# A change to a kernel

A Trainium2 kernel in raw Bass. Each change is traced through the code before it is run; then its result is given, and at the end why.

## The inputs

From the reference program:

~~~python
kernel_name = 'mk_adj_preln_d1_adj_128_a03a24'
_drawn_inputs = setup_inputs
def setup_inputs(seed: int = 0):
    np.random.seed(seed)
    _w = jnp.asarray
    def _rec_inputs():
        import jax
        import jax.numpy as jnp
        _gk = jax.random.key(seed)
        x = -0.000929 + 1 * jax.random.normal(jax.random.fold_in(_gk, 1), (8192, 128), jnp.float32)
        _a = jax.random.bernoulli(jax.random.fold_in(_gk, 2), 0.000976562, (8192, 8192))
        _a = jnp.logical_or(_a, jnp.eye(8192, dtype=bool))
        _af = _a.astype(jnp.float32)
        _af = _af * jax.random.uniform(jax.random.fold_in(_gk, 3), (8192, 8192), jnp.float32, 0.05, 1e+09)
        adj = _af
        return x, adj
    x, adj = _rec_inputs()
    def _L0_gnn_setup():
        import jax, jax.numpy as jnp
        import numpy as np
        N, F_IN, F_OUT, H = (8192, 128, 128, 4)
        NEG = -1000000000.0
        key = jax.random.key(seed)
        k1, k2, k3, k4, k5 = jax.random.split(key, 5)
        x = jax.random.normal(k1, (N, F_IN), dtype=jnp.float32)
        edge = jax.random.uniform(k2, (N, N)) < 0.05
        mask = jnp.where(edge, 0.0, NEG).astype(jnp.float32)
        def xavier(k, shape, fan_in, fan_out):
            lim = float(np.sqrt(6.0 / (fan_in + fan_out)))
            return jax.random.uniform(k, shape, minval=-lim, maxval=lim, dtype=jnp.float32)
        W = xavier(k3, (H, F_IN, F_OUT), F_IN, F_OUT)
        a_src = xavier(k4, (H, F_OUT), F_OUT, 1)
        a_tgt = xavier(k5, (H, F_OUT), F_OUT, 1)
        return {'x': x, 'mask': mask, 'W': W, 'a_src': a_src, 'a_tgt': a_tgt}
    _L0_gnn_all = _L0_gnn_setup()
    _L0_gnn_in = {k: v for k, v in _L0_gnn_all.items() if k in ('W', 'a_src', 'a_tgt', )}
    del _L0_gnn_all
    return {
        "x": x,
        "adj": adj,
        "L0_gnn_W": _L0_gnn_in["W"],
        "L0_gnn_a_src": _L0_gnn_in["a_src"],
        "L0_gnn_a_tgt": _L0_gnn_in["a_tgt"],
    }
def setup_inputs(seed=0):
    import zlib
    import numpy as np
    out = dict(_drawn_inputs(seed))
    spreads = {}
    factors = {}
    for name, (base, spread) in spreads.items():
        noise = np.random.default_rng([zlib.crc32(name.encode()), seed]).standard_normal(out[name].shape)
        drawn = base * np.exp(spread * noise) if base else spread * noise
        out[name] = jnp.asarray(drawn.astype(out[name].dtype))
    for name, factor in factors.items():
        out[name] = (out[name] * factor).astype(out[name].dtype)
    return out
~~~

## The kernel

This version passes the check below. Parts that the changes do not touch are left out, as marked.

~~~python
from contextlib import ExitStack
import concourse.bass as bass
from concourse import mybir
P = 128
F32 = mybir.dt.float32
I32 = mybir.dt.int32
U32 = mybir.dt.uint32
ALU = mybir.AluOpType
ACT = mybir.ActivationFunctionType
AX = mybir.AxisListType
EPS = 1e-5
SLOPE = 0.2
KAPPA = 2.0 ** -5
GAP = 16.5 / KAPPA
UNDERFLOW = 105.0
ROUNDING = 2.0 ** -22
class Arena:
    def __init__(self, tensor, start=0):
        self.tensor, self.at = tensor, start
    def take(self, dims, dt=F32):
        words = 1
        for d in dims:
# ... lines 23 to 33 left out
def gat_kernel(nc, x, adj, W, a_src, a_tgt, out):
    N, F = x.shape
    H, _, O = W.shape
    NT = N // P
    CH = 8
    NC = NT // CH
    assert F == P and O == P and H * O == 512 and NT % (2 * CH) == 0
    with ExitStack() as ctx:
        def sb(name, shape, dt=F32):
            return ctx.enter_context(nc.sbuf_tensor(name, shape, dt))
        c = dict(N=N, F=F, H=H, O=O, NT=NT, CH=CH, NC=NC)
        c["w_sb"] = sb("w_sb", [P, H, O])
        c["wst"] = sb("wst", [P, 2 * H])
        c["ident"] = sb("ident", [P, P])
        c["ones"] = sb("ones", [P, P])
        c["mean"] = sb("mean", [P, NT])
        c["rstd"] = sb("rstd", [P, NT])
        c["nmr"] = sb("nmr", [P, NT])
        c["flag"] = sb("flag", [1, 1], I32)
        c["arena"] = sb("arena", [P, 52200])
# ... lines 54 to 57 left out
        c["psum"] = [ctx.enter_context(nc.psum_tensor(f"ps{b}", [P, 1024], F32)) for b in range(4)]
        peaked_path(nc, ctx, c, W, a_src, a_tgt)
        dense_path(nc, ctx, c)
def peaked_path(nc, ctx, c, W, a_src, a_tgt):
    N, F, H, O, NT = (c[k] for k in ("N", "F", "H", "O", "NT"))
    w_sb, wst, ident, ones, mean, rstd, nmr, flag = (
        c[k] for k in ("w_sb", "wst", "ident", "ones", "mean", "rstd", "nmr", "flag"))
    x_t, out_t, adj_r = (c[k] for k in ("x_t", "out_t", "adj_r"))
    NP = 4
    PT = NT // NP
    G = 8
    RT = NT // G
    RC = RT * P
    NQ = 3
    WIDE = NQ * P
    FULL = NT // NQ
    STRIPS = FULL + 1
    BODY = 3
    RING = 12
    AHEAD = RING - G
    LEAD = 3
    CHUNKS = NQ * G
    assert FULL * NQ + 1 == NT and FULL % BODY == 0 and BODY * G % RING == 0
    F1 = F + 1
    def sem(name):
        return ctx.enter_context(nc.semaphore(name))
    sums = nc.dram_tensor("sums", [N + P, F], F32).ap()
    sums_t = sums.rearrange("(t p) f -> p t f", p=P)
    sums_rows = sums.rearrange("(p t) f -> p (t f)", p=P)
    ZERO = (N + P) // P * F // 13
    A = Arena(c["arena"])
# ... lines 89 to 95 left out
    first = A.take([1])
    cert = A.take([BODY, NQ, G + 1])
    hist = A.take([NT, G + 1])
# ... lines 99 to 101 left out
    base = A.take([NQ])
# ... lines 103 to 108 left out
    zero = rows.rearrange("p i q f -> p (i q f)")[:, 0:ZERO]
# ... lines 110 to 112 left out
    wsq = A.take([2 * H])
    flag_f = A.take([1])
    half = A.take([NT])
    var = A.take([NT])
    B = Arena(c["arena"], S0 + (RING - 1) * RT * WIDE)
    a_bc = B.take([2, H, O])
    a_w = B.take([2, H, O])
    stats = B.take([NT, 6])
    assert B.at <= S0 + RING * RT * WIDE
    D = Arena(c["arena"], S0)
    BT = 4
# ... lines 124 to 138 left out
    s_w = sem("weights_landed")
    s_x = [sem(f"x{i}_landed") for i in range(NP)]
    s_ones = sem("ones_set")
    s_ident = sem("ident_set")
    s_zero = sem("zero_set")
    s_const = sem("constants_set")
    s_cleared = sem("sums_cleared")
    s_weight = sem("weights_of_columns")
    s_first = sem("least_weight_of_later")
    s_set = sem("setup_vector")
    s_sqrt = sem("setup_sqrt")
    s_stat = sem("layernorm_statistics")
    f_in = [sem(f"slot{n}_landed") for n in range(RING)]
    f_turn = sem("chunk_turned")
    f_exp = sem("chunk_exped")
    f_kept = sem("cert_kept")
    f_h = sem("h_tile")
# ... lines 156 to 159 left out
    f_nb = sem("bias_ready")
    f_up = sem("place_in_range")
# ... lines 162 to 171 left out
    f_added = sem("summands_added")
# ... lines 173 to 186 left out
    g_d = sem("check_vector")
    g_n = sem("check_norms")
    g_b = sem("check_turned")
    def number(g, i):
        return g * BODY + i
    def former_of(g, i):
        return (g, i - 1) if i else (g - 1, BODY - 1)
    def latter_of(g, i):
        return (g, i + 1) if i + 1 < BODY else (g + 1, 0)
    def known(g):
        return isinstance(g, int)
    def first_strip(g, i):
        return known(g) and number(g, i) == 0
    def last_strip(g, i):
        return known(g) and number(g, i) == FULL
    def subs(g, i):
        return 1 if last_strip(g, i) else NQ
    def strips_of(engine, body):
        for i in range(BODY):
            body(0, i)
        with engine.Fori(1, FULL // BODY - 1) as g:
            for i in range(BODY):
                body(g, i)
        for i in range(BODY):
            body(FULL // BODY - 1, i)
        body(FULL // BODY, 0)
    def slot(i, r):
        return (i * G + r) % RING
    def landed(g, i, r):
        return g * (16 * BODY * G // RING) + 16 * ((i * G + r) // RING + 1)
    def piece(i, r, nq):
        return ring[:, slot(i, r), 0:RT * nq * P].rearrange("p (t j) -> p t j", t=RT)
    def acc_of(nq):
        return acc[:, 0:RT * nq * P].rearrange("p (t j) -> p t j", t=RT)
    def order(nq):
        if nq == 1:
            return [(r, 0) for r in range(G)]
        return [(r, q) for q in range(nq) for r in range(LEAD)] + [(r, q) for r in range(LEAD, G) for q in range(nq)]
    def at(Q, n):
        return Q * CHUNKS + n
    def turned_before(Q, r):
        old = r - AHEAD if r >= AHEAD else r - AHEAD + G
        last = max(n for n, (rr, _) in enumerate(order(NQ)) if rr == old)
        return at(Q - (1 if r >= AHEAD else 2), last + 1)
    def added_before(engine, g, i):
        if not known(g) or number(g, i) > 1:
            engine.wait_ge(f_added, (number(g, i) - 1) * (NQ * 16))
    def tail_of(engine, body):
        with engine.Fori(0, G // 2 - 1) as kk:
            body(kk, True)
        body(G // 2 - 1, False)
    IDX_AT, SUM_AT, COPY_AT = 11, 16, 18
    NB = 2 * RT // BT
    STORED = 16 * (RT // BT)
    CHECKS = 20
    with nc.Block() as block:
        @block.sync
        def _(sp):
            sp.dma_start(w_sb[:, :, :], W.rearrange("h f o -> f h o")).then_inc(s_w, 16)
            sp.dma_start(a_bc[:, 0], a_src.partition_broadcast(P)).then_inc(s_w, 16)
            sp.dma_start(a_bc[:, 1], a_tgt.partition_broadcast(P)).then_inc(s_w, 16)
            for i in range(NP):
                sp.dma_start(h[:, i * PT:(i + 1) * PT, 0:F], x_t[:, i * PT:(i + 1) * PT, :]).then_inc(s_x[i], 16)
            sp.wait_ge(s_zero, 1)
            sp.dma_start(sums_rows, zero.unsqueeze(1).to_broadcast([P, 13, ZERO])).then_inc(s_cleared, 16)
            def strip(g, i):
                nq, Q = subs(g, i), number(g, i)
                for r in range(G):
                    if not (known(g) and Q * G + r < RING):
                        sp.wait_ge(f_turn, turned_before(Q, r))
                    elif slot(i, r) == RING - 1:
                        sp.wait_ge(s_set, 3)
                        sp.wait_ge(s_stat, 1)
                    cols = bass.ds(Q * WIDE, nq * P)
                    sp.dma_start(piece(i, r, nq), adj_r[r, :, :, cols]).then_inc(f_in[slot(i, r)], 16)
            strips_of(sp, strip)
            sp.wait_ge(f_turn, NT * G)
            for q in range(2):
                sp.dma_start(x_rows[:, q], x_t[:, q * RT:(q + 1) * RT, :]).then_inc(t_x[q], 16)
            sp.wait_ge(f_added, NT * 16)
            for k in range(G):
                sp.dma_start(agg[:, k * RT:(k + 1) * RT, :], sums_t[:, k * RT:(k + 1) * RT, :]).then_inc(t_agg[k], 16)
            def tail(kk, more):
                for q in range(2):
                    for b in range(RT // BT):
                        sp.wait_ge(t_o, (kk * 2 + q) * (RT // BT) + b + 1)
                        sp.dma_start(out_t[:, bass.ds((kk * 2 + q) * RT + b * BT, BT), :],
                                     osb[:, q, b * BT:(b + 1) * BT]).then_inc(t_out[q], 16)
                    if more:
                        sp.dma_start(x_rows[:, q], x_t[:, bass.ds((kk * 2 + q + 2) * RT, RT), :]).then_inc(t_x[q], 16)
            tail_of(sp, tail)
            for q in range(2):
                sp.wait_ge(t_out[q], STORED * (G // 2 + 1))
        @block.gpsimd
        def _(pool):
            pool.memset(zero, 0.0).then_inc(s_zero, 1)
            pool.memset(ones[:, :], 1.0).then_inc(s_ones, 1)
            pool.wait_ge(s_ones, 1)
            pool.affine_select(ident[:, :], ones[:, :], pattern=[[-1, P]], compare_op=ALU.is_equal,
                               fill=0.0, base=0, channel_multiplier=1).then_inc(s_ident, 1)
            pool.iota(place, [[1, RT], [RT, P]], 0, 0, allow_small_or_imprecise_dtypes=True)
            pool.iota(range_at, [[RC, G]], 0, 0, allow_small_or_imprecise_dtypes=True)
            pool.iota(first, [[0, 1]], -P // 2, 1, allow_small_or_imprecise_dtypes=True)
            pool.iota(dummy, [[0, 1]], N, 1, allow_small_or_imprecise_dtypes=True).then_inc(s_const, 1)
            pool.sem_inc(f_kept, BODY)
            pool.sem_inc(t_s1, 2)
            pool.sem_inc(t_out[0], STORED)
            pool.sem_inc(t_out[1], STORED)
            def former(g, i):
                nq, Q = subs(g, i), number(g, i)
                pool.wait_ge(f_exp, at(Q, nq * G) + 2)
                pool.tensor_copy(hist[:, bass.ds(Q * NQ, nq), :], cert[:, i, 0:nq, :]).then_inc(f_kept, 1)
                pool.wait_ge(f_rows, Q + 1)
                pool.wait_ge(f_target, Q + 1)
                for q in range(nq):
                    if not (first_strip(g, i) and q == 0):
                        pool.wait_ge(f_added, (Q * NQ + q) * 16)
                    pool.sem_inc(w_pool, 1)
                    pool.indirect_dma_start(sums, bass.IndirectOffsetOnAxis(target[:, i, q:q + 1], 0), rows[:, i, q, 0:F],
                                            None, compute_op=ALU.add).then_inc(f_added, 16)
            def strip(g, i):
                if not first_strip(g, i):
                    former(*former_of(g, i))
            pool.wait_ge(s_cleared, 16)
            strips_of(pool, strip)
            former(FULL // BODY, 0)
            def tail(kk, more):
                for b in range(NB):
                    n = kk * NB + b
                    pool.wait_ge(t_m, (n + 1) * (BT // 2) + 2)
                    pool.wait_ge(t_s1, n + 1)
                    pool.tensor_tensor(s2[:, b % 2], v[:, b, :, 0:2, :], v[:, b, :, 2:4, :], ALU.add).then_inc(t_s2, 1)
                    pool.wait_ge(t_s2, n + NB + 1)
                    pool.tensor_tensor(s1[:, b], s2[:, b % 2, :, 0, :], s2[:, b % 2, :, 1, :], ALU.add).then_inc(t_s1, 1)
            tail_of(pool, tail)
        @block.tensor
        def _(pe):
            def turn_maxima(g, i, q):
                nq, s = subs(g, i), number(g, i) * NQ + q
                pe.wait_ge(f_max, s + 1)
                if not (first_strip(g, i) and q == 0):
                    pe.wait_ge(f_up, s)
                for u in range(RT):
                    mm = pe.transpose(cells_ps[:, u * P:(u + 1) * P], acc_of(nq)[:, u, q * P:(q + 1) * P], ident[:, :])
                mm.then_inc(f_mt, 1)
            def turn_idx(g, i):
                pe.wait_ge(f_idx, number(g, i) + 1)
                for q in range(subs(g, i)):
                    mm = pe.transpose(idx_ps[:, q, :], idx[:, i, q:q + 1].to_broadcast([P, P]), ident[:, :])
                mm.then_inc(f_idt, 1)
            def sum_same(g, i):
                Q = number(g, i)
                pe.wait_ge(f_same, Q + 1)
                if not first_strip(g, i):
                    pe.wait_ge(f_rows, Q)
                for q in range(subs(g, i)):
                    mm = pe.matmul(sum_ps[:, q, :], same[:, q, :],
                                   h[:, bass.ds(Q * NQ + q, 1), :].rearrange("p t f -> p (t f)"),
                                   start=True, stop=True)
                mm.then_inc(f_sum, 1)
            def strip(g, i):
                nq, Q = subs(g, i), number(g, i)
                chunks = order(nq)
                turn_maxima(g, i, 0)
                for n, (r, q) in enumerate(chunks):
                    if nq > 1 and n % LEAD == 0 and 0 < n // LEAD < nq:
                        turn_maxima(g, i, n // LEAD)
                    pe.wait_ge(f_exp, at(Q, n) + 1)
                    if q == 0:
                        pe.wait_ge(f_in[slot(i, r)], landed(g, i, r))
                    for m in range(RT):
                        mm = pe.transpose(turned_ps[n % 2][:, m, :], piece(i, r, nq)[:, m, q * P:(q + 1) * P], ident[:, :])
                    mm.then_inc(f_turn, 1)
                    if not first_strip(g, i):
                        if n == min(IDX_AT, nq * G - 3):
                            turn_idx(*former_of(g, i))
                        if n == min(SUM_AT, nq * G - 1):
                            sum_same(*former_of(g, i))
            def turn_sums(k):
                pe.wait_ge(t_agg[k], 16)
                for m in range(RT):
                    mm = pe.transpose(agg_ps[k % 2][:, m * P:(m + 1) * P], agg[:, k * RT + m, :], ident[:, :])
                mm.then_inc(t_turn, 1)
            def tail(k):
                pe.wait_ge(t_stage, k + 1)
                for m in range(0, RT, 2):
                    pe.wait_ge(t_v, (k * RT + m) // 2 + 1)
                    for i in range(2):
                        mm = pe.matmul(proj_ps[m // 2 % 2][:, i * H * O:(i + 1) * H * O],
                                       stage[:, k % 2, (m + i) * P:(m + i + 1) * P],
                                       w_sb[:, :, :].rearrange("f h o -> f (h o)"), start=True, stop=True)
                    mm.then_inc(t_p, 1)
                if k + 2 < G:
                    turn_sums(k + 2)
            pe.wait_ge(s_ident, 1)
            pe.wait_ge(f_h, NT)
            strips_of(pe, strip)
            turn_idx(FULL // BODY, 0)
            sum_same(FULL // BODY, 0)
            pe.wait_ge(f_exp, NT * G + 2)
            pe.wait_ge(g_d, 1)
            pe.matmul(proj_ps[1][:, 512:512 + 2 * H], ones[:, :], wsq[:, :], start=True, stop=True).then_inc(g_n, 1)
            pe.wait_ge(g_d, CHECKS - 2)
            pe.transpose(proj_ps[1][0:1, 0:P], bad[:, 0:1], ident[:, :]).then_inc(g_b, 1)
            pe.wait_ge(f_rows, STRIPS)
            pe.wait_ge(f_target, STRIPS)
            turn_sums(0)
            turn_sums(1)
            pe.wait_ge(g_d, CHECKS)
            for k in range(G):
                tail(k)
        @block.scalar
        def _(act):
            def strip(g, i):
                nq, Q = subs(g, i), number(g, i)
                seen = set()
                for n, (r, q) in enumerate(order(nq)):
                    if q not in seen:
                        seen.add(q)
                        act.wait_ge(f_nb, Q * NQ + q + 1)
                    act.wait_ge(f_turn, at(Q, n) + 1)
                    act.activation(turned_ps[n % 2], turned_ps[n % 2], ACT.Exp, scale=KAPPA, bias=cert[:, i, q, G:G + 1],
                                   accum_out=cert[:, i, q, r:r + 1]).then_inc(f_exp, 1)
                    if not first_strip(g, i) and n == min(COPY_AT, nq * G - 1):
                        copy_sum(*former_of(g, i))
            def copy_sum(g, i):
                nq = subs(g, i)
                act.wait_ge(f_sum, number(g, i) + 1)
                added_before(act, g, i)
                act.copy(rows[:, i, 0:nq, :], sum_ps[:, 0:nq, :]).then_inc(f_rows, 1)
            def stage_sums(k, q):
                act.wait_ge(t_turn, k + 1)
                act.copy(stage[:, q, :], agg_ps[q][:, :]).then_inc(t_stage, 1)
            def tail(kk, more):
                for w in range(RT):
                    n = kk * RT + w
                    act.wait_ge(t_v, n + 3)
                    act.wait_ge(t_m, n + 1)
                    act.activation(e[:, w % 2], v[:, 2 * w // BT, 2 * w % BT:2 * w % BT + 2], ACT.Exp).then_inc(t_e, 1)
                    act.wait_ge(t_e, n + 1)
                    act.activation(e[:, w % 2], e[:, w % 2], ACT.Relu, scale=-1.0, bias=1.0).then_inc(t_u, 1)
                    if more and w % (RT // 2) == RT // 2 - 1:
                        stage_sums(kk * 2 + w // (RT // 2) + 2, w // (RT // 2))
            act.sem_inc(f_exp, 2)
            act.wait_ge(s_const, 1)
            act.activation(h[:, :, F], first.to_broadcast([P, NT]), ACT.Exp, scale=-1.0).then_inc(s_weight, 1)
            act.wait_ge(s_stat, 3)
            act.activation(half[:, :], var[:, :], ACT.Sqrt).then_inc(s_sqrt, 1)
            act.wait_ge(s_stat, 5)
            with act.Fori(0, NT) as t:
                tile = h[:, bass.ds(t, 1), 0:F].rearrange("p t f -> p (t f)")
                act.activation(tile, tile, ACT.Relu, scale=rstd[:, bass.ds(t, 1)],
                               bias=nmr[:, bass.ds(t, 1)]).then_inc(f_h, 1)
            strips_of(act, strip)
            copy_sum(FULL // BODY, 0)
            stage_sums(0, 0)
            stage_sums(1, 1)
            tail_of(act, tail)
        @block.vector
        def _(dve):
            def piece_max(g, i, r):
                nq, Q = subs(g, i), number(g, i)
                if r == 1:
                    dve.wait_ge(f_in[slot(i, 0)], landed(g, i, 0))
                    dve.wait_ge(f_in[slot(i, 1)], landed(g, i, 1))
                    dve.tensor_tensor(acc_of(nq), piece(i, 0, nq), piece(i, 1, nq), ALU.max).then_inc(f_acc, 1)
                else:
                    dve.wait_ge(f_in[slot(i, r)], landed(g, i, r))
                    dve.wait_ge(f_acc, Q * (G - 2) + r - 1)
                    dve.tensor_tensor(acc_of(nq), acc_of(nq), piece(i, r, nq), ALU.max).then_inc(f_acc, 1)
            def last_max(g, i, q):
                nq, Q = subs(g, i), number(g, i)
                cols = slice(q * P, (q + 1) * P)
                if q == 0:
                    dve.wait_ge(f_in[slot(i, G - 1)], landed(g, i, G - 1))
                    dve.wait_ge(f_acc, (Q + 1) * (G - 2))
                dve.tensor_tensor(acc_of(nq)[:, :, cols], acc_of(nq)[:, :, cols], piece(i, G - 1, nq)[:, :, cols],
                                  ALU.max).then_inc(f_max, 1)
            def column_max(g, i, q):
                Q = number(g, i)
                s = Q * NQ + q
                dve.wait_ge(f_mt, s + 1)
                dve.tensor_reduce(cmx[:, i, q:q + 1], cells_ps[:, :], AX.X, ALU.max).then_inc(f_mx, 1)
                if q == 0:
                    dve.wait_ge(f_kept, Q + 1)
                dve.wait_ge(f_mx, s + 1)
                dve.tensor_scalar(cert[:, i, q, G:G + 1], cmx[:, i, q:q + 1], -KAPPA, None, ALU.mult).then_inc(f_nb, 1)
                dve.scalar_tensor_tensor(cells_ps[:, :], cells_ps[:, :], cmx[:, i, q:q + 1], place,
                                         ALU.is_equal, ALU.mult, accum_out=in_range[:, i, q:q + 1]).then_inc(f_up, 1)
            def find_rows(g, i):
                nq, Q = subs(g, i), number(g, i)
                dve.wait_ge(f_exp, at(Q, nq * G) + 2)
                dve.scalar_tensor_tensor(junk[:, 0:nq, :], cert[:, i, 0:nq, 0:G], 0.5,
                                         range_at.unsqueeze(1).to_broadcast([P, nq, G]),
                                         ALU.is_ge, ALU.mult).then_inc(f_hit, 1)
                dve.wait_ge(f_hit, Q + 1)
                dve.tensor_reduce(base[:, 0:nq], junk[:, 0:nq, :], AX.X, ALU.add).then_inc(f_base, 1)
                dve.wait_ge(f_base, Q + 1)
                dve.wait_ge(f_up, Q * NQ + nq)
                dve.tensor_tensor(found[:, 0:nq], base[:, 0:nq], in_range[:, i, 0:nq], ALU.add).then_inc(f_found, 1)
                dve.wait_ge(f_found, Q + 1)
                dve.tensor_scalar(idx[:, i, 0:nq], found[:, 0:nq], N - 1.0, None, ALU.min).then_inc(f_idx, 1)
            def find_same(g, i):
                nq, Q = subs(g, i), number(g, i)
                dve.wait_ge(f_idt, Q + 1)
                if not first_strip(g, i):
                    dve.wait_ge(f_sum, Q)
                dve.tensor_tensor(same[:, 0:nq, :], idx_ps[:, 0:nq, :],
                                  idx[:, i, 0:nq].unsqueeze(2).to_broadcast([P, nq, P]), ALU.is_equal).then_inc(f_same, 1)
            def find_target(g, i):
                nq, Q = subs(g, i), number(g, i)
                dve.wait_ge(f_rows, Q + 1)
                dve.tensor_scalar(later[:, 0:nq], rows[:, i, 0:nq, F], first, dummy, ALU.is_ge, ALU.mult).then_inc(f_later, 1)
                added_before(dve, g, i)
                dve.wait_ge(f_later, Q + 1)
                dve.tensor_tensor(target[:, i, 0:nq], later[:, 0:nq], idx[:, i, 0:nq], ALU.max).then_inc(f_target, 1)
            def strip(g, i):
                nq = subs(g, i)
                after, before = latter_of(g, i), former_of(g, i)
                last_max(g, i, 0)
                for q in range(nq):
                    if q + 1 < nq:
                        last_max(g, i, q + 1)
                    column_max(g, i, q)
                if not last_strip(g, i):
                    piece_max(*after, 1)
                if not first_strip(g, i):
                    find_rows(*before)
                if not last_strip(g, i):
                    piece_max(*after, 2)
                if not first_strip(g, i):
                    find_same(*before)
                if not last_strip(g, i):
                    piece_max(*after, 3)
                    piece_max(*after, 4)
                if not first_strip(g, i):
                    find_target(*before)
                if not last_strip(g, i):
                    piece_max(*after, 5)
                    piece_max(*after, 6)
            def tail(kk, more, first=False):
                def elu(w):
                    dve.wait_ge(t_u, kk * RT + w + 1)
                    at = 2 * (w % RT)
                    tiles = v[:, at // BT, at % BT:at % BT + 2].rearrange("p t h o -> p (t h o)")
                    dve.scalar_tensor_tensor(tiles, e[:, w % 2].rearrange("p t h o -> p (t h o)"), -1.0, tiles,
                                             ALU.mult, ALU.max).then_inc(t_m, 1)
                def finish(m):
                    back = 1 if m < 0 else 0
                    b = m // BT + back * NB
                    q, at = b * BT // RT, b * BT % RT
                    dve.wait_ge(t_s1, (kk - back) * NB + b + 3)
                    dve.wait_ge(t_x[q], (kk - back + 1) * 16)
                    dve.wait_ge(t_out[q], (kk - back + 1) * STORED)
                    dve.scalar_tensor_tensor(osb[:, q, at:at + BT, :], s1[:, b], 1.0 / H,
                                             x_rows[:, q, at:at + BT, :], ALU.mult, ALU.add).then_inc(t_o, 1)
                for w in range(RT):
                    n = kk * RT + w
                    m = 2 * w
                    if m % BT == 0 and not (first and m < 3 * BT):
                        finish(m - 3 * BT)
                    dve.wait_ge(t_p, n + 1)
                    if m % BT == 0:
                        dve.wait_ge(t_s2, kk * NB + m // BT + 1)
                    dve.tensor_tensor(v[:, m // BT, m % BT:m % BT + 2],
                                      h[:, bass.ds(2 * n, 2), 0:F].unsqueeze(2).to_broadcast([P, 2, H, O]),
                                      proj_ps[w % 2].rearrange("p (t h o) -> p t h o", t=2, h=H), ALU.add).then_inc(t_v, 1)
                    if w > 1 or not first:
                        elu(w - 2)
                if not more:
                    elu(RT - 2)
                    elu(RT - 1)
                    for b in range(NB - 3, NB):
                        finish(b * BT)
            dve.sem_inc(t_v, 2)
            dve.sem_inc(t_m, 2)
            dve.sem_inc(t_s2, NB)
            for i in range(NP):
                dve.wait_ge(s_x[i], 16)
                for t in range(i * PT, (i + 1) * PT):
                    ins = dve.bn_stats(stats[:, t, :], h[:, t, 0:F])
            ins.then_inc(s_set, 1)
            dve.wait_ge(s_set, 1)
            me, qe, mo, qo = (stats[:, :, i] for i in (1, 2, 4, 5))
            dve.tensor_tensor(mean[:, :], me, mo, ALU.add)
            dve.tensor_tensor(half, me, mo, ALU.subtract)
            dve.tensor_tensor(var, qe, qo, ALU.add).then_inc(s_stat, 1)
            dve.wait_ge(s_stat, 1)
            dve.tensor_scalar(mean[:, :], mean[:, :], 0.5, None, ALU.mult)
            dve.tensor_scalar(var, var, 1.0 / F, EPS, ALU.mult, ALU.add)
            dve.scalar_tensor_tensor(half, half, 0.25, half, ALU.mult, ALU.mult).then_inc(s_stat, 1)
            dve.wait_ge(s_stat, 2)
            dve.tensor_tensor(var, var, half, ALU.add).then_inc(s_stat, 1)
            dve.wait_ge(s_const, 1)
            dve.wait_ge(s_weight, 1)
            dve.tensor_scalar(first, h[:, 0, F:F1], 2.5, None, ALU.mult).then_inc(s_first, 1)
            dve.wait_ge(s_w, 48)
            for k in range(2):
                ins = dve.tensor_tensor(a_w[:, k], w_sb[:, :, :], a_bc[:, k], ALU.mult)
            ins.then_inc(s_set, 1)
            dve.wait_ge(s_set, 2)
            dve.tensor_reduce(wst[:, :].rearrange("p (k h) -> p k h", k=2), a_w, AX.X, ALU.add).then_inc(s_set, 1)
            dve.wait_ge(s_set, 3)
            dve.tensor_tensor(wsq, wst[:, :], wst[:, :], ALU.mult).then_inc(g_d, 1)
            dve.wait_ge(s_sqrt, 1)
            dve.reciprocal(rstd[:, :], half).then_inc(s_stat, 1)
            dve.wait_ge(s_stat, 4)
            dve.scalar_tensor_tensor(nmr[:, :], mean[:, :], -1.0, rstd[:, :], ALU.mult, ALU.mult).then_inc(s_stat, 1)
            dve.wait_ge(s_first, 1)
            for r in range(1, G - 1):
                piece_max(0, 0, r)
            strips_of(dve, strip)
            find_rows(FULL // BODY, 0)
            find_same(FULL // BODY, 0)
            find_target(FULL // BODY, 0)
            dve.wait_ge(f_kept, STRIPS + BODY)
            lim, neg, nrm = small[:, 0:1], small[:, 1:2], small[:, 2:3]
            count = [1]
            def done(ins):
                ins.then_inc(g_d, 1)
                count[0] += 1
                dve.wait_ge(g_d, count[0])
            done(dve.tensor_reduce(tot, hist[:, :, 0:G], AX.X, ALU.add))
            done(dve.tensor_scalar(tot, tot, 1.0, None, ALU.not_equal))
# ... lines 611 to 634 left out
def dense_path(nc, ctx, c):
    N, H, O, NT, CH, NC = (c[k] for k in ("N", "H", "O", "NT", "CH", "NC"))
    w_sb, wst, ident, rstd, nmr, flag, x_t, out_t, adj_t = (
        c[k] for k in ("w_sb", "wst", "ident", "rstd", "nmr", "flag", "x_t", "out_t", "adj_t"))
    def sem(name):
        return ctx.enter_context(nc.semaphore(name))
    A = Arena(c["arena"])
# ... lines 642 to 691 left out
    COMB = 4
    FINAL = 4
    def dense(eng, program):
        go = eng.value_load(flag[0:1, 0:1], min_val=0, max_val=1)
        with eng.If(go > 0):
            program(eng)
    def dense_sync(sp):
        sp.dma_start(h, x_t).then_inc(d_h0, 16)
        sp.sem_inc(d_out, 16)
        with sp.Fori(0, NT) as j:
            with sp.Fori(0, NC // 2) as c:
                for b in range(2):
                    n = j * NC + c * 2 + b
                    sp.wait_ge(d_turn, n + 1)
                    sp.dma_start(nat[b].rearrange("p (c j) -> p c j", c=CH),
                                 adj_t[:, bass.ds((c * 2 + b) * CH, CH), bass.ds(j * P, P)]).then_inc(d_nat[b], 16)
        with sp.Fori(0, NT) as t:
            sp.wait_ge(d_fin, t + 1)
            sp.dma_start(xrow, x_t[:, t, :]).then_inc(d_x, 16)
            with sp.Fori(0, NC // 2) as g:
                for b in range(2):
                    n = t * NC + g * 2 + b + S1
                    sp.wait_ge(d_turn, n + 1)
                    sp.dma_start(nat[b], adj_t[:, t, bass.ds((g * 2 + b) * CH * P, CH * P)]).then_inc(d_nat[b], 16)
            sp.wait_ge(d_fin, t + 2)
            sp.dma_start(out_t[:, t, :], fin).then_inc(d_out, 16)
        sp.wait_ge(d_out, (NT + 1) * 16)
    def dense_tensor(pe):
        def turn_h(k):
            pe.wait_ge(d_hc, k + 1)
            pe.transpose(pH, hc, ident[:, :]).then_inc(d_hps, 1)
            pe.wait_ge(d_hT, k + 1)
        def spread_src():
            for hd in range(H):
                mm = pe.matmul(pW[:, hd, :], w_bc[:, hd, :], hT, start=True, stop=True, skip_group_check=True)
            return mm
        def turn_adj(n, b, cycle):
            pe.wait_ge(d_nat[b], (cycle + 1) * 16)
            pe.wait_ge(d_z, n + 1)
            for c in range(CH):
                mm = pe.transpose(pT[b][:, c, :], nat[b][:, c * P:(c + 1) * P], ident[:, :])
            mm.then_inc(d_turn, 1)
        pe.sem_inc(d_turn, 2)
        pe.wait_ge(d_wbc, 1)
        with pe.Fori(0, NT) as t:
            turn_h(t)
            spread_src()
            pe.matmul(pH[:, 0:2 * H], hT, wst[:, :], start=True, stop=True).then_inc(d_small, 1)
        with pe.Fori(0, NT) as j:
            with pe.Fori(0, NC // 2) as c:
# ... lines 742 to 763 left out
    def dense_scalar(act):
        def copy_h(k, t):
            act.copy(hc, h[:, t, :]).then_inc(d_hc, 1)
            act.wait_ge(d_hps, k + 1)
            act.copy(hT, pH).then_inc(d_hT, 1)
            act.wait_ge(d_small, k + 1)
# ... lines 770 to 774 left out
        with act.Fori(0, NT) as j:
            with act.Fori(0, NC) as c:
                n = j * NC + c
                act.wait_ge(d_s, n + 1)
                for hd in range(H):
                    ins = act.activation(z[:, hd], z[:, hd], ACT.Exp, bias=nsmax[:, c, hd:hd + 1],
                                         accum_out=csum[:, c, hd:hd + 1])
                ins.then_inc(d_zfree, 1)
            act.wait_ge(d_comb, j * COMB + 2)
            act.activation(nsmax, nsmax, ACT.Exp).then_inc(d_combe, 1)
# ... lines 785 to 882 left out
        def _(sp):
            dense(sp, dense_sync)
        @block.tensor
        def _(pe):
            dense(pe, dense_tensor)
        @block.scalar
        def _(act):
            dense(act, dense_scalar)
        @block.vector
        def _(dve):
            dense(dve, dense_vector)
_INS = ["x", "adj", "L0_gnn_W", "L0_gnn_a_src", "L0_gnn_a_tgt"]
def kernel(**inputs):
# ... lines 896 to 900 left out
    for name in _INS:
        a = np.ascontiguousarray(inputs[name])
        arrays[f"in_{name}"] = a
        args.append(nc.dram_tensor(f"in_{name}", a.shape, mybir.dt.from_np(a.dtype), kind="ExternalInput").ap())
    shape = inputs["x"].shape
    args.append(nc.dram_tensor("out", shape, F32, kind="ExternalOutput").ap())
# ... lines 907 to 910 left out
~~~

## The check

Each version is built for the chip and then run in the instruction-level simulator with its race detector on. The run must end, and the outputs must be finite and agree with the reference within bounds. A version can fail by a data race, a semaphore race, a deadlock, NaN or inf, wrong values, a read of memory that it has not written, or a refusal by the build. The simulator fills memory that was never written with NaN and refuses most reads of bytes that still belong to an earlier tile. The race detector takes semaphore waits and drains, with what follows from them, as order. Queue order serves between TensorE's matmuls and transposes, except in the row-tile case below; on another engine it does not order a compute instruction's write after an earlier compute instruction's read, whatever the distance. It also counts as data races, when nothing orders them, two engines on one PSUM bank and 32-partition quadrant, reads included; two matmuls from different row tiles of one tiling mode into one bank and quadrant; and two Pool instructions in which different Q7 cores both read or both write the same 16 partitions, the cores being counted from each operand's start partition. A wait on an engine's compute instruction covers its earlier compute instructions. Most reads of SBUF or PSUM bytes last written under another tensor's name are refused, padding included.

## Change 1, to the kernel above

~~~diff
--- before.py
+++ after.py
@@ -70,14 +70,15 @@
     RC = RT * P
     NQ = 3
     WIDE = NQ * P
-    FULL = NT // NQ
-    STRIPS = FULL + 1
     BODY = 3
+    WIDTHS = [1] + [NQ] * 20 + [2, 1]
+    STRIPS = len(WIDTHS)
+    LOOP_END = BODY * 6
     RING = 12
     AHEAD = RING - G
     LEAD = 3
-    CHUNKS = NQ * G
-    assert FULL * NQ + 1 == NT and FULL % BODY == 0 and BODY * G % RING == 0
+    assert sum(WIDTHS) == NT and BODY * G % RING == 0
+    assert all(n == NQ for n in WIDTHS[1:LOOP_END])
     F1 = F + 1
     def sem(name):
         return ctx.enter_context(nc.semaphore(name))
@@ -198,18 +199,19 @@
     def first_strip(g, i):
         return known(g) and number(g, i) == 0
     def last_strip(g, i):
-        return known(g) and number(g, i) == FULL
+        return known(g) and number(g, i) == STRIPS - 1
     def subs(g, i):
-        return 1 if last_strip(g, i) else NQ
+        return WIDTHS[number(g, i)] if known(g) else NQ
+    def sets_to(g, i):
+        return sum(WIDTHS[:number(g, i)]) if known(g) else number(g, i) * NQ - (NQ - WIDTHS[0])
     def strips_of(engine, body):
         for i in range(BODY):
             body(0, i)
-        with engine.Fori(1, FULL // BODY - 1) as g:
+        with engine.Fori(1, LOOP_END // BODY) as g:
             for i in range(BODY):
                 body(g, i)
-        for i in range(BODY):
-            body(FULL // BODY - 1, i)
-        body(FULL // BODY, 0)
+        for Q in range(LOOP_END, STRIPS):
+            body(Q // BODY, Q % BODY)
     def slot(i, r):
         return (i * G + r) % RING
     def landed(g, i, r):
@@ -222,20 +224,21 @@
         if nq == 1:
             return [(r, 0) for r in range(G)]
         return [(r, q) for q in range(nq) for r in range(LEAD)] + [(r, q) for r in range(LEAD, G) for q in range(nq)]
-    def at(Q, n):
-        return Q * CHUNKS + n
-    def turned_before(Q, r):
+    def at(g, i, n):
+        return sets_to(g, i) * G + n
+    def turned_before(g, i, r):
         old = r - AHEAD if r >= AHEAD else r - AHEAD + G
-        last = max(n for n, (rr, _) in enumerate(order(NQ)) if rr == old)
-        return at(Q - (1 if r >= AHEAD else 2), last + 1)
+        prior = former_of(g, i) if r >= AHEAD else former_of(*former_of(g, i))
+        last = max(n for n, (rr, _) in enumerate(order(subs(*prior))) if rr == old)
+        return at(*prior, last + 1)
     def added_before(engine, g, i):
         if not known(g) or number(g, i) > 1:
-            engine.wait_ge(f_added, (number(g, i) - 1) * (NQ * 16))
+            engine.wait_ge(f_added, sets_to(*former_of(g, i)) * 16)
     def tail_of(engine, body):
         with engine.Fori(0, G // 2 - 1) as kk:
             body(kk, True)
         body(G // 2 - 1, False)
-    IDX_AT, SUM_AT, COPY_AT = 11, 16, 18
+    IDX_AT, SUM_AT, COPY_AT = 8, 13, 15
     NB = 2 * RT // BT
     STORED = 16 * (RT // BT)
     CHECKS = 20
@@ -245,20 +248,26 @@
             sp.dma_start(w_sb[:, :, :], W.rearrange("h f o -> f h o")).then_inc(s_w, 16)
             sp.dma_start(a_bc[:, 0], a_src.partition_broadcast(P)).then_inc(s_w, 16)
             sp.dma_start(a_bc[:, 1], a_tgt.partition_broadcast(P)).then_inc(s_w, 16)
-            for i in range(NP):
-                sp.dma_start(h[:, i * PT:(i + 1) * PT, 0:F], x_t[:, i * PT:(i + 1) * PT, :]).then_inc(s_x[i], 16)
-            sp.wait_ge(s_zero, 1)
-            sp.dma_start(sums_rows, zero.unsqueeze(1).to_broadcast([P, 13, ZERO])).then_inc(s_cleared, 16)
+            def load_x():
+                for i in range(NP):
+                    sp.dma_start(h[:, i * PT:(i + 1) * PT, 0:F], x_t[:, i * PT:(i + 1) * PT, :]).then_inc(s_x[i], 16)
+            def clear_sums():
+                sp.wait_ge(s_zero, 1)
+                sp.dma_start(sums_rows, zero.unsqueeze(1).to_broadcast([P, 13, ZERO])).then_inc(s_cleared, 16)
             def strip(g, i):
                 nq, Q = subs(g, i), number(g, i)
                 for r in range(G):
                     if not (known(g) and Q * G + r < RING):
-                        sp.wait_ge(f_turn, turned_before(Q, r))
+                        sp.wait_ge(f_turn, turned_before(g, i, r))
                     elif slot(i, r) == RING - 1:
                         sp.wait_ge(s_set, 3)
                         sp.wait_ge(s_stat, 1)
-                    cols = bass.ds(Q * WIDE, nq * P)
+                    cols = bass.ds(sets_to(g, i) * P, nq * P)
                     sp.dma_start(piece(i, r, nq), adj_r[r, :, :, cols]).then_inc(f_in[slot(i, r)], 16)
+                if known(g) and Q == 0:
+                    load_x()
+                if known(g) and Q == 1:
+                    clear_sums()
             strips_of(sp, strip)
             sp.wait_ge(f_turn, NT * G)
             for q in range(2):
@@ -294,13 +303,13 @@
             pool.sem_inc(t_out[1], STORED)
             def former(g, i):
                 nq, Q = subs(g, i), number(g, i)
-                pool.wait_ge(f_exp, at(Q, nq * G) + 2)
-                pool.tensor_copy(hist[:, bass.ds(Q * NQ, nq), :], cert[:, i, 0:nq, :]).then_inc(f_kept, 1)
+                pool.wait_ge(f_exp, at(g, i, nq * G) + 2)
+                pool.tensor_copy(hist[:, bass.ds(sets_to(g, i), nq), :], cert[:, i, 0:nq, :]).then_inc(f_kept, 1)
                 pool.wait_ge(f_rows, Q + 1)
                 pool.wait_ge(f_target, Q + 1)
                 for q in range(nq):
                     if not (first_strip(g, i) and q == 0):
-                        pool.wait_ge(f_added, (Q * NQ + q) * 16)
+                        pool.wait_ge(f_added, (sets_to(g, i) + q) * 16)
                     pool.sem_inc(w_pool, 1)
                     pool.indirect_dma_start(sums, bass.IndirectOffsetOnAxis(target[:, i, q:q + 1], 0), rows[:, i, q, 0:F],
                                             None, compute_op=ALU.add).then_inc(f_added, 16)
@@ -309,7 +318,7 @@
                     former(*former_of(g, i))
             pool.wait_ge(s_cleared, 16)
             strips_of(pool, strip)
-            former(FULL // BODY, 0)
+            former((STRIPS - 1) // BODY, (STRIPS - 1) % BODY)
             def tail(kk, more):
                 for b in range(NB):
                     n = kk * NB + b
@@ -322,7 +331,7 @@
         @block.tensor
         def _(pe):
             def turn_maxima(g, i, q):
-                nq, s = subs(g, i), number(g, i) * NQ + q
+                nq, s = subs(g, i), sets_to(g, i) + q
                 pe.wait_ge(f_max, s + 1)
                 if not (first_strip(g, i) and q == 0):
                     pe.wait_ge(f_up, s)
@@ -337,11 +346,13 @@
             def sum_same(g, i):
                 Q = number(g, i)
                 pe.wait_ge(f_same, Q + 1)
-                if not first_strip(g, i):
+                if first_strip(g, i):
+                    pe.wait_ge(f_h, NT)
+                else:
                     pe.wait_ge(f_rows, Q)
                 for q in range(subs(g, i)):
                     mm = pe.matmul(sum_ps[:, q, :], same[:, q, :],
-                                   h[:, bass.ds(Q * NQ + q, 1), :].rearrange("p t f -> p (t f)"),
+                                   h[:, bass.ds(sets_to(g, i) + q, 1), :].rearrange("p t f -> p (t f)"),
                                    start=True, stop=True)
                 mm.then_inc(f_sum, 1)
             def strip(g, i):
@@ -349,9 +360,9 @@
                 chunks = order(nq)
                 turn_maxima(g, i, 0)
                 for n, (r, q) in enumerate(chunks):
-                    if nq > 1 and n % LEAD == 0 and 0 < n // LEAD < nq:
-                        turn_maxima(g, i, n // LEAD)
-                    pe.wait_ge(f_exp, at(Q, n) + 1)
+                    if n % LEAD == LEAD - 1 and n // LEAD + 1 < nq:
+                        turn_maxima(g, i, n // LEAD + 1)
+                    pe.wait_ge(f_exp, at(g, i, n) + 1)
                     if q == 0:
                         pe.wait_ge(f_in[slot(i, r)], landed(g, i, r))
                     for m in range(RT):
@@ -379,10 +390,9 @@
                 if k + 2 < G:
                     turn_sums(k + 2)
             pe.wait_ge(s_ident, 1)
-            pe.wait_ge(f_h, NT)
             strips_of(pe, strip)
-            turn_idx(FULL // BODY, 0)
-            sum_same(FULL // BODY, 0)
+            turn_idx((STRIPS - 1) // BODY, (STRIPS - 1) % BODY)
+            sum_same((STRIPS - 1) // BODY, (STRIPS - 1) % BODY)
             pe.wait_ge(f_exp, NT * G + 2)
             pe.wait_ge(g_d, 1)
             pe.matmul(proj_ps[1][:, 512:512 + 2 * H], ones[:, :], wsq[:, :], start=True, stop=True).then_inc(g_n, 1)
@@ -403,12 +413,22 @@
                 for n, (r, q) in enumerate(order(nq)):
                     if q not in seen:
                         seen.add(q)
-                        act.wait_ge(f_nb, Q * NQ + q + 1)
-                    act.wait_ge(f_turn, at(Q, n) + 1)
+                        act.wait_ge(f_nb, sets_to(g, i) + q + 1)
+                    act.wait_ge(f_turn, at(g, i, n) + 1)
                     act.activation(turned_ps[n % 2], turned_ps[n % 2], ACT.Exp, scale=KAPPA, bias=cert[:, i, q, G:G + 1],
                                    accum_out=cert[:, i, q, r:r + 1]).then_inc(f_exp, 1)
                     if not first_strip(g, i) and n == min(COPY_AT, nq * G - 1):
                         copy_sum(*former_of(g, i))
+                if first_strip(g, i):
+                    layer_norm()
+            def layer_norm():
+                act.wait_ge(s_stat, 3)
+                act.activation(half[:, :], var[:, :], ACT.Sqrt).then_inc(s_sqrt, 1)
+                act.wait_ge(s_stat, 5)
+                with act.Fori(0, NT) as t:
+                    tile = h[:, bass.ds(t, 1), 0:F].rearrange("p t f -> p (t f)")
+                    act.activation(tile, tile, ACT.Relu, scale=rstd[:, bass.ds(t, 1)],
+                                   bias=nmr[:, bass.ds(t, 1)]).then_inc(f_h, 1)
             def copy_sum(g, i):
                 nq = subs(g, i)
                 act.wait_ge(f_sum, number(g, i) + 1)
@@ -430,15 +450,8 @@
             act.sem_inc(f_exp, 2)
             act.wait_ge(s_const, 1)
             act.activation(h[:, :, F], first.to_broadcast([P, NT]), ACT.Exp, scale=-1.0).then_inc(s_weight, 1)
-            act.wait_ge(s_stat, 3)
-            act.activation(half[:, :], var[:, :], ACT.Sqrt).then_inc(s_sqrt, 1)
-            act.wait_ge(s_stat, 5)
-            with act.Fori(0, NT) as t:
-                tile = h[:, bass.ds(t, 1), 0:F].rearrange("p t f -> p (t f)")
-                act.activation(tile, tile, ACT.Relu, scale=rstd[:, bass.ds(t, 1)],
-                               bias=nmr[:, bass.ds(t, 1)]).then_inc(f_h, 1)
             strips_of(act, strip)
-            copy_sum(FULL // BODY, 0)
+            copy_sum((STRIPS - 1) // BODY, (STRIPS - 1) % BODY)
             stage_sums(0, 0)
             stage_sums(1, 1)
             tail_of(act, tail)
@@ -464,7 +477,7 @@
                                   ALU.max).then_inc(f_max, 1)
             def column_max(g, i, q):
                 Q = number(g, i)
-                s = Q * NQ + q
+                s = sets_to(g, i) + q
                 dve.wait_ge(f_mt, s + 1)
                 dve.tensor_reduce(cmx[:, i, q:q + 1], cells_ps[:, :], AX.X, ALU.max).then_inc(f_mx, 1)
                 if q == 0:
@@ -475,14 +488,14 @@
                                          ALU.is_equal, ALU.mult, accum_out=in_range[:, i, q:q + 1]).then_inc(f_up, 1)
             def find_rows(g, i):
                 nq, Q = subs(g, i), number(g, i)
-                dve.wait_ge(f_exp, at(Q, nq * G) + 2)
+                dve.wait_ge(f_exp, at(g, i, nq * G) + 2)
                 dve.scalar_tensor_tensor(junk[:, 0:nq, :], cert[:, i, 0:nq, 0:G], 0.5,
                                          range_at.unsqueeze(1).to_broadcast([P, nq, G]),
                                          ALU.is_ge, ALU.mult).then_inc(f_hit, 1)
                 dve.wait_ge(f_hit, Q + 1)
                 dve.tensor_reduce(base[:, 0:nq], junk[:, 0:nq, :], AX.X, ALU.add).then_inc(f_base, 1)
                 dve.wait_ge(f_base, Q + 1)
-                dve.wait_ge(f_up, Q * NQ + nq)
+                dve.wait_ge(f_up, sets_to(g, i) + nq)
                 dve.tensor_tensor(found[:, 0:nq], base[:, 0:nq], in_range[:, i, 0:nq], ALU.add).then_inc(f_found, 1)
                 dve.wait_ge(f_found, Q + 1)
                 dve.tensor_scalar(idx[:, i, 0:nq], found[:, 0:nq], N - 1.0, None, ALU.min).then_inc(f_idx, 1)
@@ -500,6 +513,39 @@
                 added_before(dve, g, i)
                 dve.wait_ge(f_later, Q + 1)
                 dve.tensor_tensor(target[:, i, 0:nq], later[:, 0:nq], idx[:, i, 0:nq], ALU.max).then_inc(f_target, 1)
+            def layer_norm():
+                for i in range(NP):
+                    dve.wait_ge(s_x[i], 16)
+                    for t in range(i * PT, (i + 1) * PT):
+                        ins = dve.bn_stats(stats[:, t, :], h[:, t, 0:F])
+                ins.then_inc(s_set, 1)
+                dve.wait_ge(s_set, 1)
+                me, qe, mo, qo = (stats[:, :, i] for i in (1, 2, 4, 5))
+                dve.tensor_tensor(mean[:, :], me, mo, ALU.add)
+                dve.tensor_tensor(half, me, mo, ALU.subtract)
+                dve.tensor_tensor(var, qe, qo, ALU.add).then_inc(s_stat, 1)
+                dve.wait_ge(s_stat, 1)
+                dve.tensor_scalar(mean[:, :], mean[:, :], 0.5, None, ALU.mult)
+                dve.tensor_scalar(var, var, 1.0 / F, EPS, ALU.mult, ALU.add)
+                dve.scalar_tensor_tensor(half, half, 0.25, half, ALU.mult, ALU.mult).then_inc(s_stat, 1)
+                dve.wait_ge(s_stat, 2)
+                dve.tensor_tensor(var, var, half, ALU.add).then_inc(s_stat, 1)
+                dve.wait_ge(s_const, 1)
+                dve.wait_ge(s_weight, 1)
+                dve.tensor_scalar(first, h[:, 0, F:F1], 2.5, None, ALU.mult).then_inc(s_first, 1)
+                dve.wait_ge(s_w, 48)
+                for k in range(2):
+                    ins = dve.tensor_tensor(a_w[:, k], w_sb[:, :, :], a_bc[:, k], ALU.mult)
+                ins.then_inc(s_set, 1)
+                dve.wait_ge(s_set, 2)
+                dve.tensor_reduce(wst[:, :].rearrange("p (k h) -> p k h", k=2), a_w, AX.X, ALU.add).then_inc(s_set, 1)
+                dve.wait_ge(s_set, 3)
+                dve.tensor_tensor(wsq, wst[:, :], wst[:, :], ALU.mult).then_inc(g_d, 1)
+                dve.wait_ge(s_sqrt, 1)
+                dve.reciprocal(rstd[:, :], half).then_inc(s_stat, 1)
+                dve.wait_ge(s_stat, 4)
+                dve.scalar_tensor_tensor(nmr[:, :], mean[:, :], -1.0, rstd[:, :], ALU.mult, ALU.mult).then_inc(s_stat, 1)
+                dve.wait_ge(s_first, 1)
             def strip(g, i):
                 nq = subs(g, i)
                 after, before = latter_of(g, i), former_of(g, i)
@@ -507,21 +553,23 @@
                 for q in range(nq):
                     if q + 1 < nq:
                         last_max(g, i, q + 1)
+                    if q == nq - 1 and not first_strip(g, i):
+                        find_rows(*before)
                     column_max(g, i, q)
+                if first_strip(g, i):
+                    layer_norm()
                 if not last_strip(g, i):
                     piece_max(*after, 1)
                 if not first_strip(g, i):
-                    find_rows(*before)
+                    find_same(*before)
                 if not last_strip(g, i):
                     piece_max(*after, 2)
-                if not first_strip(g, i):
-                    find_same(*before)
                 if not last_strip(g, i):
                     piece_max(*after, 3)
-                    piece_max(*after, 4)
                 if not first_strip(g, i):
                     find_target(*before)
                 if not last_strip(g, i):
+                    piece_max(*after, 4)
                     piece_max(*after, 5)
                     piece_max(*after, 6)
             def tail(kk, more, first=False):
@@ -561,44 +609,13 @@
             dve.sem_inc(t_v, 2)
             dve.sem_inc(t_m, 2)
             dve.sem_inc(t_s2, NB)
-            for i in range(NP):
-                dve.wait_ge(s_x[i], 16)
-                for t in range(i * PT, (i + 1) * PT):
-                    ins = dve.bn_stats(stats[:, t, :], h[:, t, 0:F])
-            ins.then_inc(s_set, 1)
-            dve.wait_ge(s_set, 1)
-            me, qe, mo, qo = (stats[:, :, i] for i in (1, 2, 4, 5))
-            dve.tensor_tensor(mean[:, :], me, mo, ALU.add)
-            dve.tensor_tensor(half, me, mo, ALU.subtract)
-            dve.tensor_tensor(var, qe, qo, ALU.add).then_inc(s_stat, 1)
-            dve.wait_ge(s_stat, 1)
-            dve.tensor_scalar(mean[:, :], mean[:, :], 0.5, None, ALU.mult)
-            dve.tensor_scalar(var, var, 1.0 / F, EPS, ALU.mult, ALU.add)
-            dve.scalar_tensor_tensor(half, half, 0.25, half, ALU.mult, ALU.mult).then_inc(s_stat, 1)
-            dve.wait_ge(s_stat, 2)
-            dve.tensor_tensor(var, var, half, ALU.add).then_inc(s_stat, 1)
             dve.wait_ge(s_const, 1)
-            dve.wait_ge(s_weight, 1)
-            dve.tensor_scalar(first, h[:, 0, F:F1], 2.5, None, ALU.mult).then_inc(s_first, 1)
-            dve.wait_ge(s_w, 48)
-            for k in range(2):
-                ins = dve.tensor_tensor(a_w[:, k], w_sb[:, :, :], a_bc[:, k], ALU.mult)
-            ins.then_inc(s_set, 1)
-            dve.wait_ge(s_set, 2)
-            dve.tensor_reduce(wst[:, :].rearrange("p (k h) -> p k h", k=2), a_w, AX.X, ALU.add).then_inc(s_set, 1)
-            dve.wait_ge(s_set, 3)
-            dve.tensor_tensor(wsq, wst[:, :], wst[:, :], ALU.mult).then_inc(g_d, 1)
-            dve.wait_ge(s_sqrt, 1)
-            dve.reciprocal(rstd[:, :], half).then_inc(s_stat, 1)
-            dve.wait_ge(s_stat, 4)
-            dve.scalar_tensor_tensor(nmr[:, :], mean[:, :], -1.0, rstd[:, :], ALU.mult, ALU.mult).then_inc(s_stat, 1)
-            dve.wait_ge(s_first, 1)
             for r in range(1, G - 1):
                 piece_max(0, 0, r)
             strips_of(dve, strip)
-            find_rows(FULL // BODY, 0)
-            find_same(FULL // BODY, 0)
-            find_target(FULL // BODY, 0)
+            find_rows((STRIPS - 1) // BODY, (STRIPS - 1) % BODY)
+            find_same((STRIPS - 1) // BODY, (STRIPS - 1) % BODY)
+            find_target((STRIPS - 1) // BODY, (STRIPS - 1) % BODY)
             dve.wait_ge(f_kept, STRIPS + BODY)
             lim, neg, nrm = small[:, 0:1], small[:, 1:2], small[:, 2:3]
             count = [1]
~~~

### Trace

1. Hunks in order (NT=64, G=8, RT=8, BODY=3, RING=12, AHEAD=4, LEAD=3).
- Constants: `WIDTHS` = 1, twenty 3s, 2, 1 (sum 64), STRIPS=23, LOOP_END=18.
- `last_strip`, `subs`, `sets_to`, `strips_of`: strips 0–2 static, g=1..5 looped, strips 18–22 static.
- `at`, `turned_before`, `added_before` use `sets_to`; IDX_AT, SUM_AT, COPY_AT = 8, 13, 15.
- SP: x loads (`s_x`) after strip 0; clearing of `sums` (`s_cleared`, source `zero`) after strip 1.
- Pool: counts on `f_exp`, `f_added`, index of `hist`.
- PE: `f_h` wait moved into `sum_same` of strip 0; `turn_maxima` one chunk earlier.
- ACT: layer norm after strip 0.
- DVE: layer norm inside strip 0; `find_rows` before the last `column_max`; `find_same`, `find_target` earlier.

2. Counts. `sets_to` known: Q=1→1, Q=2→4, Q=3→7; loop form 3Q−2 gives 7 at Q=3, 49 at Q=17; Q=21→61, Q=22→63. `at(7,1,8)`=63·8+8=512=NT·G, matching `wait_ge(f_turn, NT * G)`. The loop form of `former_of` reaches back two strips: at g=1, i=0 that is Q=1, i=1 that is Q=2, never Q=0, so width 3 is right. `former` inside the loop at g=1, i=0 is (0,2), Q=2, sets 4. `f_kept` ends at 3+23=26=STRIPS+BODY. `landed(7,1,7)`: 7·32+16·(15//12+1)=256; slot 3 gets two loads per g for g=0..6 (224), plus (7,0,r=3) and (7,1,r=7): 256. Agreed.

3. `turned_before`. Strip 1, r=4: old=0, prior strip 0, order(1), last=0, waits `f_turn`≥1; slot 0 held piece (0,r=0). PE's transpose of it follows `turn_maxima(0,0,0)`, behind `f_max`≥1, behind DVE's reads of all pieces of strip 0. Strip 22, r=4: prior width 2, order(2) = six lead chunks then pairs; old=0 last at n=3, wait 61·8+4. Covered.

4. Startup deadlock? SP: strip 0 slots 0–7, x loads, strip 1 r=0..2, then r=3 (slot 11) waits `s_set`≥3, `s_stat`≥1. DVE: pieces of strip 0, `column_max` (`f_kept`≥1 from Pool's `sem_inc` 3), then `layer_norm`, needing `s_x` (already issued) and `s_sqrt`. ACT reaches its `layer_norm` after strip 0's eight exps, needing `f_nb`≥1 and `f_turn` 1..8; PE's strip 0 needs only `f_max`, `f_exp` (seeded 2), `f_in`. No cycle. Pool waits `s_cleared`, issued after strip 1's loads, which need `f_turn`≥4 only. PE's `f_h` wait at strip 1, n=13, follows ACT's layer norm, done before ACT's strip 1. Acyclic.

5. Steady state, width 3, DVE order: last_max 0, last_max 1, column_max 0, last_max 2, column_max 1, find_rows(prev), column_max 2. PE: turn_maxima 0; n=2 turn_maxima 1 (`f_max` s+1, `f_up` s from column_max 0); n=5 turn_maxima 2; n=8 `turn_idx(prev)` needs `f_idx`. `find_rows(prev)` waits `f_exp` ≥ end of prev +2, which ACT reaches without strip Q. ACT n=3 needs `f_nb` of q=1, produced after PE's n=2 step. n=13 `sum_same` needs `find_same(prev)`, after `piece_max(next,1)`, whose slots SP loads once `f_turn` passes chunks of strip Q−1. `find_target` waits `f_rows` from ACT n=15, after `piece_max(next,3)`, likewise from Q−1. `piece_max(next,4)` needs r=0 of strip Q turned, n=6. No cycle. Width 2 (Q=21): idx 8, sum 13, copy 15 ≤ nq·G−1=15; ACT n=15 needs PE n=15. Width 1 (Q=22): `find_rows(21)` precedes `column_max`, needs ACT's exps of 21; ACT's `copy_sum(20)` after n=15 needs `f_added` for strips before 19's end, from Pool, which needs `f_target` 19 and earlier. Acyclic.

6. `cert`, `in_range` reuse: `find_rows(prev)` reads `cert[:, i_prev]`; `column_max` writes `cert[:, i]`, a different i with BODY=3. `f_up` wait in `find_rows` covers `in_range`. `base`, `found`, `junk` are chained by semaphores within a strip; across strips `find_same` waits `f_idt`, which follows `f_idx`. Closed.

7. The moved clearing DMA. `zero = rows.rearrange(...)[:, 0:ZERO]`, ZERO = 65·128//13 = 640 words. `rows[:, i, q, :]` holds F1=129 columns (it receives `sum_ps` from `h[..., :]` and is read at column F), so `rows[:, 0, 0:1, :]` starts at word 0, inside `zero`. The DMA reads `zero` and increments `s_cleared` by 16. Only `pool.wait_ge(s_cleared, 16)` waits on it. The first write to `rows[:, 0]` after that read is ACT's `copy_sum(0,0)` at strip 1, n=15: `act.copy(rows[:, i, 0:nq, :], ...)`. Does it follow Pool's wait? Its waits: `f_sum`≥1; `added_before` is skipped as number 0 ≤ 1. Things Pool increments after the `s_cleared` wait and before its tail: `f_kept` beyond 3, `w_pool`, `f_added`. DVE waits `f_kept`≥Q+1: Q=0,1,2 are met by the seed of 3, incremented before the wait on `s_cleared`. DVE's `added_before` first applies at number 2. So nothing before ACT's `copy_sum(0,0)` carries `s_cleared`.

8. The unchanged kernel has the same missing wait as far as the printed lines go: there `copy_sum(0,0)` also precedes any `f_kept`≥4. The difference to resolve is the position on SP's queue. Before, the clear was issued ahead of every `adj` load, and ACT's copy followed waits on `f_in` from later SP DMAs. The Trainium skill, "DMA: Bandwidth & Descriptors", states that the semaphore write is strongly ordered after earlier writes of that SDMA engine, and that within a queue a later descriptor's completion implies an earlier one has finished reading; 128-partition transfers use all 16 engines. A later SP load landing thus covers the clear's read of `zero`. The question becomes whether ACT's copy now follows a load issued after `clear_sums()`.

9. After the change the clear is issued after strip 1's loads; strip 2's loads follow. `copy_sum(0,0)` waits `f_sum`≥1 ← PE `sum_same(0,0)` waits `f_same`≥1 ← DVE `find_same(0,0)` in strip 1, which comes after `piece_max(*after, 1)` with after=(0,2): waits `f_in[slot(2,0)=4]`≥32 and slot 5≥32, i.e. strip 2's r=0,1 loads, issued after the clear. The same-queue chain still exists, so on that reading the read precedes the overwrite. If only waits that lead back to `s_cleared` gave order, the old version would also have failed, unless the path differs, and it does not by step 8. The chain persists.

10. Other moved accesses. x loads write `h[..., 0:F]`, ACT writes `h[:, :, F]`: disjoint. `first` is read by ACT before `s_weight`, overwritten by DVE after it, read in `find_target` after `s_first`. `a_bc`, `a_w`, `stats` in slot 11 are guarded at strip 1, r=3 by `s_set`≥3, `s_stat`≥1. `place` read is covered by the kept `s_const` wait. PSUM views (`cells_ps`, `idx_ps`, `sum_ps`, `turned_ps`) are left out. With reordering, DVE's read of `idx_ps` in `find_same` may overlap PE's writes of `sum_ps`? `sum_same` waits `f_same`, so no. PE `turn_idx(Q)` against ACT's `sum_ps` read of Q−1: `f_idx` Q+1 follows `find_target(Q−1)`, which waited `f_rows`. `turn_idx` at n=8 follows `turn_maxima` 2, but `column_max` 2 on `cells_ps` is unordered with it; `cells_ps` fills 1024 words, a whole tensor, so another bank. ACT's `copy_sum(Q)` against DVE `find_same(Q+1)`: `f_idt` follows `find_target(Q)`. Ordered.

11. Counts agree, no cycle is found, and the bank pairs are ordered. The riskiest new access is the clear's read of `zero` against ACT's write to `rows[:, 0]`, closed through `piece_max`'s `f_in` wait on strip 2's loads before `find_same(0,0)`. Forecast: pass, with a data race as the remaining risk.

Verdict before the run: it passes the check (chance of passing: 66 in 100).

### Result

The version passed the check. It also gave the right result on a Trainium2 chip.

## Why change 1 passed

A near version failed with a data race:

~~~text
RaceCondition: Single-core race (core 0)
READ(arena) without proper synchronization with prior op WRITE(arena) which is Pool instruction #9, but this READ is only synchronized with Pool instructions through #8.
Prior Instruction I-521 :  PL Iota out=[dt.float32@arena_set+48192:[[52200, 128], [1, 1024]]] pattern=[[1, 8], [8, 128]] base=0 channel_multiplier=0 
[cut]
~~~

From that version to this one:

~~~diff
--- before.py
+++ after.py
@@ -610,4 +610,5 @@
             dve.sem_inc(t_m, 2)
             dve.sem_inc(t_s2, NB)
+            dve.wait_ge(s_const, 1)
             for r in range(1, G - 1):
                 piece_max(0, 0, r)
~~~

The most fragile spot is DVE's first read of `place`. Pool fills it with `pool.iota(place, [[1, RT], [RT, P]], ...)`, the `pattern=[[1, 8], [8, 128]]` of I-521. Only the fourth iota, into `dummy`, increments `s_const`. The deciding rule comes from the check: a read of what another engine wrote needs a wait on the writer or on a later compute instruction of that engine, or a drain with what follows from it.

In the original kernel, DVE's setup block waited on `s_const` before any strip. The change moves that block into `layer_norm()`, which runs after `column_max(0, 0, 0)`, so the copy of the wait inside it comes too late. The passing version keeps a separate `dve.wait_ge(s_const, 1)` before `piece_max(0, 0, r)`.

The near version lacks that line. The message is cut before the reader; it is likely the `scalar_tensor_tensor` in `column_max` that takes `place`. Its chain to Pool then runs `f_mt` ← PE ← `s_ident`, likely the "through #8", one short of #9.

`f_kept`≥1 gives no cover. It is met by `pool.sem_inc(f_kept, BODY)`, which is attached to no engine instruction. The Trainium skill, "PSUM — Partial Sum Buffer", states that an increment from a sequencer-only instruction does not signal completion of earlier engine work. The near version on the chip: not run.

The trace in hindsight. Step 10 decided it: "`place` read is covered by the kept `s_const` wait". It gave this one line, and step 11 ranked another access as riskiest.

Step 4 is false in "need `f_turn`≥4 only": strip 1's load at r=3 also waits `s_set`≥3 and `s_stat`≥1. No cycle follows. Step 5 is false in "strips before 19's end": `copy_sum(20)` waits for `sets_to` of strip 19, 55 sets, which end with strip 18. That asks for less, so no cycle follows there either.

The counts recheck: 512, 256, 26, 640, slot 4 at 32.

Step 10's bank claims, such as `cells_ps` being "a whole tensor", rested on left-out PSUM views; the run reported no conflict. The doubt of steps 7 to 9 about `zero` against `rows[:, 0]` is settled for the checker only: no race was reported, likely through strip 2's `f_in` waits.

To carry over. When a setup block moves later on an engine's queue, list each wait it held and find the first read that each wait covered. Any such read that now comes before the block, here `place` behind `s_const`, needs the wait kept in front of it, unless another wait or a drain already covers the writer.
